# A change to a kernel

A Trainium2 kernel in raw Bass. Each change is traced through the code before it is run; then its result is given, and at the end why.

## The inputs

From the reference program:

~~~python
kernel_name = 'mk_conv_preact_d4_conv_nhwc96_04ac01'
~~~

The reference program's inputs, by name, type and shape:

~~~text
x: float32 [8, 64, 64, 96]
L0_conv_in_proj_w: float32 [384, 96]
L0_conv_conv_w: float32 [192, 1, 3, 3]
L0_conv_conv_b: float32 [192]
L0_conv_x_proj_w: float32 [152, 192]
L0_conv_dt_projs_w: float32 [768, 6]
L0_conv_A_logs: float32 [768, 16]
L0_conv_Ds: float32 [768]
L0_conv_dt_projs_bias: float32 [768]
L0_conv_norm_w: float32 [192]
L0_conv_norm_b: float32 [192]
L0_conv_out_proj_w: float32 [96, 192]
L1_conv_in_proj_w: float32 [384, 96]
L1_conv_conv_w: float32 [192, 1, 3, 3]
L1_conv_conv_b: float32 [192]
L1_conv_x_proj_weight: float32 [4, 38, 192]
L1_conv_dt_projs_weight: float32 [4, 192, 6]
L1_conv_dt_projs_bias: float32 [4, 192]
L1_conv_A_logs: float32 [768, 16]
L1_conv_Ds: float32 [768]
L1_conv_direction_Bs: float32 [4, 16]
L1_conv_pf_w1: float32 [32, 2]
L1_conv_pf_b1: float32 [32]
L1_conv_pf_w2: float32 [4, 32]
L1_conv_pf_b2: float32 [4]
L1_conv_ln_g: float32 [192]
L1_conv_ln_b: float32 [192]
L1_conv_out_proj_w: float32 [96, 192]
L2_conv_in_proj_w: float32 [384, 96]
L2_conv_conv_w: float32 [192, 1, 3, 3]
L2_conv_conv_b: float32 [192]
L2_conv_x_proj_weight: float32 [4, 38, 192]
L2_conv_dt_projs_weight: float32 [4, 192, 6]
L2_conv_dt_projs_bias: float32 [4, 192]
L2_conv_A_logs: float32 [768, 16]
L2_conv_Ds: float32 [768]
L2_conv_ln_gamma: float32 [192]
L2_conv_ln_beta: float32 [192]
L2_conv_out_proj_w: float32 [96, 192]
L3_conv_in_proj_w: float32 [384, 96]
L3_conv_conv_w: float32 [192, 1, 3, 3]
L3_conv_conv_b: float32 [192]
L3_conv_x_proj_weight: float32 [4, 38, 192]
L3_conv_dt_projs_weight: float32 [4, 192, 6]
L3_conv_dt_projs_bias: float32 [4, 192]
L3_conv_A_logs: float32 [768, 16]
L3_conv_Ds: float32 [768]
L3_conv_ln_gamma: float32 [192]
L3_conv_ln_beta: float32 [192]
L3_conv_out_proj_w: float32 [96, 192]
~~~

## The kernel

This version passes the check below. Parts that the changes do not touch are left out, as marked.

~~~python
from contextlib import ExitStack
import numpy as np
import concourse.bass as bass
from concourse import mybir
ALU = mybir.AluOpType
ACT = mybir.ActivationFunctionType
AX_X = mybir.AxisListType.X
F32 = mybir.dt.float32
F32R = mybir.dt.float32r
U32 = mybir.dt.uint32
P = 128
HH = WW = 64
L = HH * WW
DM = 96
DI = 192
DB = DI - P
K = 4
N = 16
R = 6
XD = R + 2 * N
G8 = P // N
UN = DI // G8
UA = P // G8
CH = 1024
NC = L // CH
SL = 512
NS = L // SL
BLK = L // P
RDA = 4
RH = 8
LEAD = 5
Z_AT = (6, 16)
ACT_STEPS = {6: [("soft", 0, 0)], 8: [("split", 2)], 9: [("soft", 0, 1)], 10: [("soft", 0, 2)], 11: [("soft", 0, 3)],
             12: [("soft", 0, 4)], 16: [("soft", 1, 0)], 17: [("soft", 1, 1)], 18: [("soft", 1, 2), ("split", 0)],
             19: [("soft", 1, 3)], 20: [("split", 1)], 21: [("soft", 1, 4)]}
REST_AT, DU_B_AT, OUT_A_AT = (10, 21), 6, 22
POOL_STEPS = {7: [("split", 2)], 10: [("soft", 0, 0)], 12: [("soft", 0, 1)], 14: [("soft", 0, 2)], 15: [("split", 0)],
              18: [("split", 1)], 22: [("soft", 1, 0)], 25: [("soft", 1, 1)]}
CREDIT = 32
PADW = WW + 2
LAYERS = [
# ... lines 42 to 46 left out
def unit_place(t):
    if t < UA:
        return True, t % 4, t // 4
    return False, (t - UA) % 2, (t - UA) // 2
def by_columns(ap):
    return ap.rearrange("p (h w) -> p w h", w=WW)
def span(i, n):
    return slice(i * n, (i + 1) * n) if isinstance(i, int) else bass.ds(i * n, n)
def by_order(spec):
    d = spec["dirs"]
    return list(range(K)) if d[0] == "g" else [d.index(kind) for kind in ("n", "rn", "w", "rw")]
def build(nc, B, layers, t_in, out):
    ctx = ExitStack()
    with ctx:
        def sb(name, shape, dt=F32):
            return ctx.enter_context(nc.sbuf_tensor(name, shape, dt))
        def sem(name):
            return ctx.enter_context(nc.semaphore(name))
        def dram(name, shape):
            return nc.dram_tensor(name, shape, F32, kind="Internal").ap()
# ... lines 67 to 73 left out
        w_in = sb("w_in", [DM, 2 * DI])
# ... lines 75 to 83 left out
        V_D, V_DTB, V_CB, V_G, V_B, V_DS = 0, 4, 8, 9, 10, 13
# ... lines 85 to 98 left out
        SHARED = 36 * CH
        with nc.sbuf_tensor("split_parts", [P, 12 * CH], F32R) as parts:
            pass
        arena = sb("arena", [P, SHARED])
        at = [0]
        def place(n, start=None):
            if start is not None:
                at[0] = start
            a = arena[:, at[0]:at[0] + n]
            at[0] += n
            return a
# ... lines 110 to 126 left out
        xdt = [place(L), place(L)]
        x_in = place(L)
        xn = place(PADW * PADW)
        xn_img = xn[0:DM, :].rearrange("p (h w) -> p h w", w=PADW)
        xdr = [place(L, 6 * L), place(L)]
        tok_x = place(BLK * DI, 2 * L)
        tok_g = [place(BLK * DI, 0)]
        permA, permB = zip(*[(place(L), place(L)) for _ in range(2)])
        xdt_tab = [place(L), place(L)]
        tok_g.append(place(BLK * DI))
        x_all = place(L, 7 * L)
        xg = place(L, 0)
        gates = place(L, 6 * L), place(L, 8 * L)
        sq = [place(2 * SL, 3 * L), place(2 * SL)]
        rs = [place(SL) for _ in range(3)]
        xout = [place(SL) for _ in range(2)]
        yin = [(place(L, 0), place(L)), (place(L), place(L))]
        tok_o = [place(BLK * DI), place(BLK * DI)]
        ytok = [place(BLK * DI, 0)] + [place(BLK * DI) for _ in range(K - 1)]
        xg_tab = place(L)
        gates_tab = place(L, 0), place(L)
        spread = place(4 * 4 * P, 0)
        cw_rows = place(9 * DI, 2048)
        coords = place(K * L, 4096)
        hid = [place(SL), place(SL)]
        logit = [place(4 * P) for _ in range(3)]
        red = [place(P) for _ in range(3)]
        ps = ctx.enter_context(nc.psum_tensor("banks", [P, 8, 512], F32))
        def bank(i, rows=P, cols=512, row0=0):
            return ps[row0:row0 + rows, i, 0:cols]
        ps_dt = ps[:, 0:2, :].rearrange("p a b -> p (a b)")
        ps_du = [ps[:, 2 + 2 * i:4 + 2 * i, :].rearrange("p a b -> p (a b)") for i in range(2)]
        ps_y = ps[:, 6:8, :].rearrange("p a b -> p (a b)")
        class Count:
            def __init__(self, c, m, k):
                self.c, self.m, self.k = (c, m, k) if not isinstance(c, int) else (None, 0, c * m + k)
            def __add__(self, n):
                return Count(self.c, self.m, self.k + n) if self.c is not None else Count(0, 0, self.k + n)
            def __sub__(self, n):
                return self + -n
            def __mul__(self, n):
                return Count(self.c, self.m * n, self.k * n) if self.c is not None else Count(0, 0, self.k * n)
        class Signal:
            def __init__(self, name, per, credit=CREDIT):
                self.h, self.per, self.credit = sem(name), per, credit
            def at(self, gb, n):
                b, g0 = gb
                n = n if isinstance(n, Count) else Count(0, 0, n)
                v = g0 * self.per + n.k + self.credit
                assert v >= 0
                if n.c is not None:
                    v = n.c * n.m + v
                return v if isinstance(b, int) else b * self.per + v
        CHK = K * NC
        CONV_ENDS = [4 * (i // 3) + (1, 2, 4)[i % 3] for i in range(3 * NS // 2)]
        const_in = sem("const_in")
        const_ok = sem("const_ok")
        wts_in = sem("wts_in")
        wts_ok = sem("wts_ok")
        init_dve = sem("init_dve")
        setup_dve = sem("setup_dve")
        setup_exp = sem("setup_exp")
# ... lines 189 to 191 left out
        x_ld = Signal("x_loaded", 16, 0)
# ... lines 193 to 209 left out
        dt_f = Signal("dt_spread", CHK * UN)
        du_f = Signal("du_spread", CHK * UN)
        ex = Signal("decay_ready", CHK * UN)
        dbu = Signal("dbu_ready", CHK * UN)
        sc = Signal("scanned", CHK * UN)
        ca = Signal("carry_kept", CHK * UN)
        pr = Signal("times_c", CHK * UN)
        yq = Signal("y_summed", CHK * 6)
        ev = Signal("y_out", CHK * 2)
        stA = Signal("yA_stored", CHK * 16, 0)
        stB = Signal("yB_stored", CHK * 16, 0)
        z_pe = Signal("z_ready", CHK * 2)
        z_act = Signal("z_taken", CHK * 2)
        sp_a = Signal("softplus_abs", CHK * 2)
        sp_e = Signal("softplus_exp", CHK * 2)
        sp_w = Signal("softplus_one_plus", CHK * 2)
        sp_l = Signal("softplus_log", CHK * 2)
        sp_r = Signal("softplus_rest", CHK * 2)
        sp_s = Signal("softplus_partial", CHK * 2)
        dt_ok = Signal("dt_ready", CHK * 2)
# ... lines 230 to 235 left out
        zz_pe = Signal("gate_summed", 3 * NS // 2)
        zz_act = Signal("gate_ready", 2 * NS)
        mu_pe = Signal("mean_ready", NS)
        yc = Signal("y_centred", NS)
        sq_act = Signal("squares_ready", NS)
        va_pe = Signal("variance_ready", NS)
        ln_act = Signal("log_variance", NS)
        rs_act = Signal("rstd_ready", NS)
        yn = Signal("y_normed", NS)
        af = Signal("y_affine", NS)
        gt = Signal("y_gated", NS)
        op_pe = Signal("out_projected", NS)
        xo = Signal("x_out", NS)
        xo_st = [Signal(f"x_stored{i}", NS // 2 * 16, 0) for i in range(2)]
        tk_pe = Signal("tokens_turned", BLK // 2)
        tk_cp = Signal("tokens_copied", BLK // 2)
        tk_st = Signal("tokens_stored", 4 * 16, 0)
        tg = [Signal(f"tokens_gathered{i}", K // 2 * BLK * 16, 0) for i in range(2)]
        pm_cpA = Signal("gatheredA_copied", K * NS)
        pm_cpB = Signal("gatheredB_copied", K * NS)
        ga_pe = Signal("gatheredA_turned", K * NS)
        gb_pe = Signal("gatheredB_turned", K * NS)
        yt_ld = [Signal(f"scan_y_loaded{i}", 2 * 32, 0) for i in range(2)]
# ... lines 259 to 270 left out
        def reverse(kind):
            return "r" in kind
        def stored(kind):
            return int("w" in kind)
        def place_of(c, kind):
            return c * -1 + (NC - 1) if reverse(kind) else c
        def x_tiles(tab, k):
            return (xs_one, xs_two)[k % 2 if tab else 0]
        def ln_eps(li, rows=P):
            return vecA[0:rows, 11:12] if layers[li]["eps"] == 1e-6 else vecA[0:rows, 12:13]
        def per_layer():
            for i, spec in enumerate(layers):
                yield i, spec, i * B, spec["dirs"][0] == "g"
        def loaded(eng, li, b, c, k):
            s, one = (ld_mix, (2 + 2 * K) * 16) if mixed[li] else (ld_all, 64)
            alike = sum(q == mixed[li] for q in mixed[:li])
            eng.wait_ge(s[k % 2].h, s[k % 2].at((b, alike * B), Count(c, 2 * one, (k // 2 + 1) * one)))
        def nxt(c, k):
            return (c, k + 1) if k < K - 1 else (c + 1, 0)
        def chunks(eng, body):
            with eng.Fori(0, NC - 1) as c:
                for k in range(K):
                    body(c, k, False)
            for k in range(K):
                body(NC - 1, k, k == K - 1)
        def uno(c, k, t):
            return Count(c, K * UN, k * UN + t)
        def cno(c, k):
            return Count(c, K, k)
        def passed(eng):
            eng.sem_inc(step_done[eng], 1)
        def credit(eng, *signals):
            for s in signals:
                eng.sem_inc(s.h, CREDIT)
        @block.sync
        def _(sp):
            sp.wait_ge(init_dve, 1)
            for dst, src in ((ident[:], t_in["c_ident"]), (spread, t_in["c_spread"]), (gather8[:], t_in["c_gather8"]),
                             (mean192[:], t_in["c_mean192"]), (mean3[:], t_in["c_mean3"]), (order[:], t_in["c_order"])):
                sp.dma_start(dst, src).then_inc(const_in, 16)
            for li, spec, g0, tab in per_layer():
                src_x = t_in["x"] if li == 0 else stream[li - 1]
                dst_x = out if li == len(layers) - 1 else stream[li]
                nm = spec["name"] + "_"
                if li:
                    for i in range(2):
                        sp.wait_ge(xo_st[i].h, xo_st[i].at((0, g0), 0))
                loads = [(w_in[:], t_in[nm + "in_proj_w"]),
                         (cw_rows[0:DM, :], t_in[nm + "conv_w"].unsqueeze(0).broadcast_to([DM, 9 * DI])),
                         (w_dt[0:R, :], t_in[nm + spec["dtw"]]), (a_neg[:], t_in[nm + "A_logs"]),
# ... lines 321 to 325 left out
                for j, k in enumerate(by_order(spec)):
                    for dst, rows in ((w_xpA, slice(0, P)), (w_xpB, slice(P, DI))):
                        loads.append((dst[:, j * XD:(j + 1) * XD], t_in[nm + spec["xproj"]][rows, k * XD:(k + 1) * XD]))
                if tab:
                    loads += [(dir_b[R:R + N, :], t_in[nm + "direction_Bs"]),
                              (coords[0:2, :], t_in["c_coords"]),
                              (pf[0:2, 0:32], t_in[nm + "pf_w1"]), (pf[0:32, 32:33], t_in[nm + "pf_b1"]),
                              (pf[0:32, 36:40], t_in[nm + "pf_w2"]),
                              (pf[:, 40:44], t_in[nm + "pf_b2"].unsqueeze(0).broadcast_to([P, K]))]
                for dst, src in loads:
                    sp.dma_start(dst, src).then_inc(wts_in, 16)
                sp.wait_ge(wts_ok, ready[li])
                with sp.Fori(0, B) as b:
                    gb, tb, nb = (b, g0), (b, 0), (b, g0 - B * sum(is_tab[:li]))
                    ld = ld_mix if mixed[li] else ld_all
                    def load(c, k):
                        par = k % 2
                        sp.wait_ge(z_pe.h, z_pe.at(gb, cno(c, k) * 2))
                        passed(sp)
                        kind = spec["dirs"][k]
                        cols = span(place_of(c, kind), CH)
                        sp.dma_start(rank[0:R, :], xd_d[k, 0:R, cols]).then_inc(ld_r.h, 16)
                        sp.wait_ge(ev.h, ev.at(gb, (cno(c, k) - 1) * 2))
                        passed(sp)
                        sp.wait_ge(pr.h, pr.at(gb, (cno(c, k) - 1) * UN))
                        passed(sp)
                        sp.wait_ge(du_ok.h, du_ok.at(gb, cno(c, k) * 2))
                        passed(sp)
                        src, (xA, xB) = k if tab else stored(kind), x_tiles(tab, k)
                        sp.dma_start(xA, xs_d[src, 0:P, cols]).then_inc(ld[par].h, 16)
                        sp.dma_start(xB[0:DB, :], xs_d[src, P:DI, cols]).then_inc(ld[par].h, 16)
                        for dst, row in ((bt[par], R), (ct[par], R + N)):
                            if mixed[li]:
                                for m in range(K):
                                    alike = reverse(spec["dirs"][m]) == reverse(kind)
                                    src = (xd_d if alike else xr_d)[m, row:row + N, cols].unsqueeze(1).broadcast_to([N, G8 // K, CH])
                                    sp.dma_start(dst[m:P:K, :], src).then_inc(ld[par].h, 16)
                            else:
                                src = xd_d[k, row:row + N, cols].unsqueeze(1).broadcast_to([N, G8, CH])
                                sp.dma_start(dst, src).then_inc(ld[par].h, 16)
                    sp.dma_start(x_in[0:DM, :], src_x[b]).then_inc(x_ld.h, 16)
                    if tab:
                        for q in range(4):
                            blocks = slice(q * BLK // 4, (q + 1) * BLK // 4)
                            sp.wait_ge(tk_cp.h, tk_cp.at(tb, (q + 1) * BLK // 8))
                            sp.dma_start(xtok_d.rearrange("(n p) d -> p n d", p=P)[:, blocks, :],
                                         tok_x.rearrange("p (n d) -> p n d", d=DI)[:, blocks, :]).then_inc(tk_st.h, 16)
                        for k in range(K):
                            sp.wait_ge(pm_dve.h, pm_dve.at(gb, k + 1))
                            sp.wait_ge(pm_act.h, pm_act.at(gb, k + 1))
# ... lines 376 to 403 left out
                    def body(c, k, last):
                        if not last:
                            load(*nxt(c, k))
                        if last:
                            sp.wait_ge(lo_ok.h, lo_ok.at(gb, CHK * 3))
                            passed(sp)
                            sp.dma_start(x_all[0:DM, :], src_x[b]).then_inc(x_again.h, 16)
                        if not tab:
                            return
                        cols = span(c, CH)
                        sp.wait_ge(ev.h, ev.at(gb, cno(c, k) * 2 + 1))
                        passed(sp)
                        sp.dma_start(y_d[k, 0:P, cols], yoA).then_inc(stA.h, 16)
                        sp.wait_ge(ev.h, ev.at(gb, cno(c, k) * 2 + 2))
                        passed(sp)
                        sp.dma_start(y_d[k, P:DI, cols], yoB[0:DB, :]).then_inc(stB.h, 16)
                    if tab or mixed[li]:
                        load(0, 0)
# ... lines 422 to 424 left out
                    if tab:
                        sp.wait_ge(stA.h, stA.at(tb, CHK * 16))
                        passed(sp)
                        sp.wait_ge(stB.h, stB.at(tb, CHK * 16))
                        passed(sp)
                        for k in range(K):
# ... lines 431 to 433 left out
                            sp.dma_start(yin[k % 2][1][0:DB, :], y_d[k, P:DI, :]).then_inc(yt_ld[k % 2].h, 16)
                        sp.wait_ge(yt_pe.h, yt_pe.at(tb, K * BLK // 2))
                        for k in range(K):
                            if k == 2:
                                for i in range(2, K):
                                    sp.wait_ge(ys_st[i].h, ys_st[i].at(tb, BLK * 16))
                            sp.wait_ge(ys_st[k].h, ys_st[k].at(tb, BLK * 16))
                            sp.dma_start(ytok[k].rearrange("p (n d) -> p n d", d=DI),
                                         ytok_d[k].rearrange("(n p) d -> p n d", p=P)).then_inc(yr_ld.h, 16)
                    for s in range(NS):
                        sp.wait_ge(xo.h, xo.at(gb, s + 1))
                        passed(sp)
                        sp.dma_start(dst_x[b][:, s * SL:(s + 1) * SL], xout[s % 2][0:DM, :]).then_inc(xo_st[s % 2].h, 16)
            for i in range(2):
                sp.wait_ge(xo_st[i].h, xo_st[i].at((0, len(layers) * B), 0))
        @block.tensor
        def _(pe):
            credit(pe, gn_pe, cv_pe, xp_pe, dt_f, du_f, yq, z_pe, zz_pe, mu_pe, va_pe, op_pe,
                   tk_pe, ga_pe, gb_pe, yt_pe, yb_pe)
            pe.wait_ge(const_ok, 1)
            for li, spec, g0, tab in per_layer():
                if tab:
                    pe.wait_ge(wts_in, 16 * counts[li])
                    for i in range(K * NS):
                        if i >= 2:
                            pe.wait_ge(setup_act, i - 1)
                        pe.matmul(bank(i % 2, 32), pf[0:2, 0:32], coords[0:2, i * SL:(i + 1) * SL],
                                  start=True, stop=True).then_inc(setup_pe, 1)
                        pe.wait_ge(setup_act, i + 1)
                        for q in range(4):
                            blk = 4 * i + q
                            mm = pe.matmul(ps[:, 2, 4 * blk:4 * blk + 4], hid[i % 2][0:32, q * P:(q + 1) * P],
                                           pf[0:32, 36:40], start=True, stop=True)
                        mm.then_inc(setup_pe, 1)
                pe.wait_ge(wts_ok, ready[li])
                with pe.Fori(0, B) as b:
                    gb, tb, nb = (b, g0), (b, 0), (b, g0 - B * sum(is_tab[:li]))
                    for i in range(2):
                        pe.wait_ge(gn_dve.h, gn_dve.at(gb, (9, 12)[i]))
                        pe.matmul(ps[0:DM, i, 0:1], mean3[:], gn_v[:, 3 * i:3 * i + 1], start=True, stop=True).then_inc(gn_pe.h, 1)
                    pe.wait_ge(gn_dve.h, gn_dve.at(gb, 13))
                    rows = SL // WW
                    def conv(i, outs):
                        if i >= 4:
                            pe.wait_ge(cv_act.h, cv_act.at(gb, CONV_ENDS[i - 4]))
                        for tap in range(9):
                            dy, dx = divmod(tap, 3)
                            for p0, m, d0, s in outs:
                                mm = pe.matmul(bank(i % 4, m, SL, p0), w_conv[:, tap * DI + d0:tap * DI + d0 + m],
                                               xn_img[:, s * rows + dy:s * rows + dy + rows, dx:dx + WW],
                                               start=tap == 0, stop=tap == 8)
                        mm.then_inc(cv_pe.h, 1)
                    def xproj(o, s, A, B):
                        i = o * NS + s
                        if i >= 4:
                            pe.wait_ge(xp_dve.h, xp_dve.at(gb, 2 * (i - 3)))
                        out_rows, w = bank(4 + i % 4, 2 * XD), slice(2 * o * XD, 2 * (o + 1) * XD)
                        pe.matmul(out_rows, w_xpA[:, w], A, start=True, stop=False)
                        pe.matmul(out_rows, w_xpB[:, w], B, start=False, stop=True).then_inc(xp_pe.h, 2)
                    def xproj_rows(pair):
                        pe.wait_ge(cv_act.h, cv_act.at(gb, CONV_ENDS[3 * pair + 2]))
                        for s in (2 * pair, 2 * pair + 1):
                            cols = slice(s * SL, (s + 1) * SL)
                            xproj(0, s, xcA[:, cols], xcB[0:DB, cols])
                    def to_tokens(pair):
                        pe.wait_ge(cv_act.h, cv_act.at(gb, CONV_ENDS[3 * pair + 2]))
                        per = BLK // NS
                        for i in range(pair * per, (pair + 1) * per):
                            if i >= 4:
                                pe.wait_ge(tk_cp.h, tk_cp.at(tb, i - 3))
                            for q in range(2):
                                blk = 2 * i + q
                                pe.transpose(ps[:, 4 + i % 4, q * DI:q * DI + P], xcA[:, blk * P:(blk + 1) * P], ident[:])
                                mm = pe.transpose(ps[:, 4 + i % 4, q * DI + P:(q + 1) * DI], xcB[0:DB, blk * P:(blk + 1) * P],
                                                  ident[0:DB, 0:DB])
                            mm.then_inc(tk_pe.h, 1)
                    for pair in range(NS // 2):
                        s = 2 * pair
# ... lines 512 to 524 left out
                    for k in range(K if tab else 0):
# ... lines 526 to 528 left out
                        for m in range(NS):
# ... lines 530 to 536 left out
                            for q in range(4):
                                blk = 4 * m + q
                                mm = pe.transpose(ps[:, m % 2, q * P:(q + 1) * P], tok_g[k % 2][:, blk * DI:blk * DI + P], ident[:])
                            mm.then_inc(ga_pe.h, 1)
                            passed(pe)
                            for q in range(4):
                                blk = 4 * m + q
                                mm = pe.transpose(ps[0:DB, 2 + m % 2, q * P:(q + 1) * P],
                                                  tok_g[k % 2][:, blk * DI + P:(blk + 1) * DI], ident[:])
                            mm.then_inc(gb_pe.h, 1)
                        a, bb = permA[k % 2], permB[k % 2]
                        pe.wait_ge(pm_dve.h, pm_dve.at(gb, k + 1))
                        pe.wait_ge(pm_act.h, pm_act.at(gb, k + 1))
                        for s in range(NS):
# ... lines 551 to 555 left out
                            pe.matmul(o, w_xpB[:, k * XD:(k + 1) * XD], bb[0:DB, s * SL:(s + 1) * SL],
                                      start=False, stop=True).then_inc(xp_pe.h, 1)
                    pe.wait_ge(xp_dve.h, xp_dve.at(gb, K * NS))
                    def z(c, k, half, spread_so_far):
                        if half == 0:
                            pe.wait_ge(ld_r.h, ld_r.at(gb, (cno(c, k) + 1) * 16))
                        d0, m = (0, P) if half == 0 else (P, DB)
                        pe.wait_ge(ex.h, ex.at(gb, spread_so_far))
                        for h in range(2):
                            mm = pe.matmul(ps_dt[0:m, h * SL:(h + 1) * SL], w_dt[:, k * DI + d0:k * DI + d0 + m],
                                           rank[:, h * SL:(h + 1) * SL], start=True, stop=True)
                        mm.then_inc(z_pe.h, 1)
                    def spread_rows(dst, tile, par, group, part):
                        for h in range(2):
                            for j, src in enumerate((hi[tile][par], lo[tile][par])):
                                v = (group * 4 + part) * P
                                mm = pe.matmul(dst[:, h * SL:(h + 1) * SL], spread_r[:, v:v + P],
                                               src[:, h * SL:(h + 1) * SL], start=j == 0, stop=j == 1)
                        return mm
                    def unit(c, k, t, z_before=None):
# ... lines 576 to 581 left out
                        for what in ("dt", "du") if z_before is None else ("du", "dt"):
# ... lines 583 to 587 left out
                            else:
                                pe.wait_ge(sc.h, sc.at(gb, u - 1))
                                spread_rows(ps_du[t % 2], "duA" if first else "mixB", k % 2,
                                            rg if first else 2 + rg, part).then_inc(du_f.h, 1)
                    def quad(c, k, m):
                        pe.wait_ge(pr.h, pr.at(gb, uno(c, k, 4 * m + 4)))
                        if m == 0:
                            pe.wait_ge(ev.h, ev.at(gb, cno(c, k) * 2))
                        if m == 4:
                            pe.wait_ge(ev.h, ev.at(gb, cno(c, k) * 2 + 1))
                        for h in range(2):
                            for t in range(4 * m, 4 * m + 4):
                                _, rg, part = unit_place(t)
                                mm = pe.matmul(ps_y[32 * rg:32 * rg + 32, h * SL:(h + 1) * SL],
                                               gather8[:, part * 32:(part + 1) * 32],
                                               state[t % RH][:, h * SL:(h + 1) * SL], start=part == 0, stop=part == 3)
                        mm.then_inc(yq.h, 1)
                    def body(c, k, last):
                        for t in range(LEAD, UN if last else UN + LEAD):
# ... lines 607 to 626 left out
                    if tab:
                        for i in range(K * BLK // 2):
# ... lines 629 to 635 left out
                            for q in range(2):
                                blk = 2 * m + q
                                pe.transpose(ps[:, i % 4, q * DI:q * DI + P], yin[k % 2][0][:, blk * P:(blk + 1) * P], ident[:])
                                mm = pe.transpose(ps[:, i % 4, q * DI + P:(q + 1) * DI],
                                                  yin[k % 2][1][0:DB, blk * P:(blk + 1) * P], ident[0:DB, 0:DB])
                            mm.then_inc(yt_pe.h, 1)
                        pe.wait_ge(yt_act.h, yt_act.at(tb, K * BLK // 2))
                        pe.wait_ge(yr_ad.h, yr_ad.at(tb, 3))
                        for i in range(2 * NS):
# ... lines 645 to 648 left out
                            for q in range(4):
                                blk = 4 * m + q
                                c0, w = (0, P) if half == 0 else (P, DB)
                                mm = pe.transpose(ps[0:w, i % 4, q * P:(q + 1) * P],
                                                  ytok[0][:, blk * DI + c0:blk * DI + c0 + w], ident[:])
                            mm.then_inc(yb_pe.h, 1)
                        pe.wait_ge(yb_cp.h, yb_cp.at(tb, 2 * NS))
                    pe.wait_ge(xg_ok.h, xg_ok.at(gb, 1))
                    pe.wait_ge(ex.h, ex.at(gb, CHK * UN))
                    xg_now = xg_tab if tab else xg
                    for i in range(3 * NS // 2):
                        pair, j = divmod(i, 3)
                        if i >= 2:
                            pe.wait_ge(zz_act.h, zz_act.at(gb, CONV_ENDS[i - 2]))
                        s = 2 * pair + (j == 1)
                        for p0, m, d0, q in ([(0, P, DI, s)] if j < 2 else [(0, DB, DI + P, s), (DB, DB, DI + P, s + 1)]):
                            mm = pe.matmul(bank(i % 2, m, SL, p0), w_in[:, d0:d0 + m], xg_now[0:DM, q * SL:(q + 1) * SL],
                                           start=True, stop=True)
                        mm.then_inc(zz_pe.h, 1)
                    pe.wait_ge(ev.h, ev.at(gb, CHK * 2))
                    pe.wait_ge(sc.h, sc.at(gb, CHK * UN))
                    for s in range(NS + 3):
                        if s < NS:
                            if s >= 2:
                                pe.wait_ge(yc.h, yc.at(gb, s - 1))
                            cols = slice(s * SL, (s + 1) * SL)
                            pe.matmul(bank(6 + s % 2), mean192[:], y_sum[0][:, cols], start=True, stop=False)
                            pe.matmul(bank(6 + s % 2), mean192[0:DB, :], y_sum[1][0:DB, cols],
                                      start=False, stop=True).then_inc(mu_pe.h, 1)
                        v = s - 1
                        if 0 <= v < NS:
                            pe.wait_ge(sq_act.h, sq_act.at(gb, v + 1))
                            if v >= 2:
                                pe.wait_ge(ln_act.h, ln_act.at(gb, v - 1))
                            pe.matmul(bank(2 + v % 2), mean192[:], sq[v % 2][:, 0:SL], start=True, stop=False)
                            pe.matmul(bank(2 + v % 2), mean192[0:DB, :], sq[v % 2][0:DB, SL:2 * SL],
                                      start=False, stop=True).then_inc(va_pe.h, 1)
                        o = s - 3
                        if 0 <= o < NS:
                            pe.wait_ge(gt.h, gt.at(gb, o + 1))
                            if o >= 2:
                                pe.wait_ge(xo.h, xo.at(gb, o - 1))
                            cols = slice(o * SL, (o + 1) * SL)
                            pe.matmul(bank(4 + o % 2, DM), w_outA[:], y_sum[0][:, cols], start=True, stop=False)
                            pe.matmul(bank(4 + o % 2, DM), w_outB[:], y_sum[1][0:DB, cols],
                                      start=False, stop=True).then_inc(op_pe.h, 1)
                    pe.wait_ge(xo.h, xo.at(gb, NS))
        @block.scalar
        def _(act):
            credit(act, gn_act, cv_act, pm_act, pm_cpB, ys0, ex, ca, z_act, sp_a, sp_e, sp_w, sp_l, hi_ok,
                   zz_act, sq_act, ln_act, rs_act, af, yt_act)
            for li, spec, g0, tab in per_layer():
                act.wait_ge(wts_in, 16 * counts[li])
                act.activation(a_neg[:], a_neg[:], ACT.Exp).then_inc(setup_exp, 1)
                if tab:
                    for i in range(K * NS):
                        act.wait_ge(setup_pe, 2 * i + 1)
                        if i >= 2:
                            act.wait_ge(setup_pe, 2 * (i - 1))
                        act.activation(hid[i % 2][0:32, :], bank(i % 2, 32), ACT.Gelu, bias=pf[0:32, 32:33]).then_inc(setup_act, 1)
                    act.wait_ge(setup_dve, 3)
                    act.activation(logit[1], logit[1], ACT.Exp).then_inc(setup_exp, 1)
                act.wait_ge(wts_ok, ready[li])
                with act.Fori(0, B) as b:
# ... lines 713 to 746 left out
                    def decays(c, k, t):
                        u = uno(c, k, t)
                        act.wait_ge(dt_f.h, dt_f.at(gb, u + 1))
                        act.wait_ge(sc.h, sc.at(gb, u - RDA + 1))
                        act.activation(decay[(t) % RDA], ps_dt, ACT.Exp,
                                       scale=a_neg[:, k * UN + t:k * UN + t + 1]).then_inc(ex.h, 1)
                    def keep(c, k, t):
                        act.wait_ge(sc.h, sc.at(gb, uno(c, k, t) + 1))
                        end = 0 if reverse(spec["dirs"][k]) else CH - 1
                        act.activation(carry[:, k * UN + t:k * UN + t + 1], state[t % RH][:, end:end + 1],
                                       ACT.Copy).then_inc(ca.h, 1)
# ... lines 758 to 781 left out
                    def split(c, k, i):
                        s = (dt_ok, du_ok, du_ok)[i]
                        act.wait_ge(s.h, s.at(gb, cno(c, k) * 2 + (1, 1, 2)[i]))
                        act.activation(hi[("dtA", "duA", "mixB")[i]][k % 2], (rz[0], az[0], rz[1])[i], ACT.Copy).then_inc(hi_ok.h, 1)
# ... lines 786 to 820 left out
                    if tab:
# ... lines 822 to 830 left out
                            ins.then_inc(yt_act.h, 1)
                        act.wait_ge(yb_cp.h, yb_cp.at(tb, 2 * NS))
                    act.wait_ge(pr.h, pr.at(gb, CHK * UN))
                    for i in range(3 * NS // 2):
                        act.wait_ge(zz_pe.h, zz_pe.at(gb, i + 1))
                        pair, j = divmod(i, 3)
                        zA, zB = gates_tab if tab else gates
                        for p0, m, dst, s in ([(0, P, zA, 2 * pair + j)] if j < 2 else
                                              [(q * DB, DB, zB, 2 * pair + q) for q in range(2)]):
                            act.activation(dst[0:m, s * SL:(s + 1) * SL], bank(i % 2, m, SL, p0), ACT.Silu).then_inc(zz_act.h, 1)
                    act.preload_act_table_set("natural_log_exp_and_others")
                    for s in range(NS + 2):
                        if s < NS:
                            act.wait_ge(yc.h, yc.at(gb, s + 1))
                            if s >= 2:
                                act.wait_ge(va_pe.h, va_pe.at(gb, s - 1))
                            cols = slice(s * SL, (s + 1) * SL)
                            act.activation(sq[s % 2][:, 0:SL], y_sum[0][:, cols], ACT.Square)
                            act.activation(sq[s % 2][0:DB, SL:2 * SL], y_sum[1][0:DB, cols], ACT.Square).then_inc(sq_act.h, 1)
                        v = s - 1
                        if 0 <= v < NS:
                            act.wait_ge(va_pe.h, va_pe.at(gb, v + 1))
                            if v >= 3:
                                act.wait_ge(yn.h, yn.at(gb, v - 2))
                            act.activation(rs[v % 3], bank(2 + v % 2), ACT.Ln, bias=ln_eps(li)).then_inc(ln_act.h, 1)
                            act.wait_ge(ln_act.h, ln_act.at(gb, v + 1))
                            act.activation(rs[v % 3], rs[v % 3], ACT.Exp, scale=-0.5).then_inc(rs_act.h, 1)
# ... lines 858 to 866 left out
        def _(dve):
# ... lines 868 to 877 left out
            for li, spec, g0, tab in per_layer():
                dve.wait_ge(wts_in, 16 * counts[li])
                dve.tensor_tensor(w_conv[:].rearrange("p (t d) -> p t d", d=DI),
                                  cw_rows[0:DM, :].rearrange("p (t d) -> p t d", d=DI),
                                  w_in[:, 0:DI].unsqueeze(1).broadcast_to([DM, 9, DI]), ALU.mult).then_inc(wts_ok, 1)
                exps = li + 1 + sum(is_tab[:li])
                dve.wait_ge(setup_exp, exps)
# ... lines 885 to 898 left out
                    dve.tensor_reduce(red[1], lg[1], AX_X, ALU.add).then_inc(setup_dve, 1)
                    dve.wait_ge(setup_dve, 4)
                    dve.reciprocal(red[2], red[1]).then_inc(setup_dve, 1)
                    dve.wait_ge(setup_dve, 5)
                    for k in range(K):
                        dve.tensor_tensor(w_pos[:, k * BLK:(k + 1) * BLK], lg[1][:, k * BLK:(k + 1) * BLK, k],
                                          red[2][:, k * BLK:(k + 1) * BLK], ALU.mult).then_inc(wts_ok, 1)
                with dve.Fori(0, B) as b:
                    gb, tb, nb = (b, g0), (b, 0), (b, g0 - B * sum(is_tab[:li]))
                    dve.wait_ge(x_ld.h, x_ld.at(gb, 16))
                    for s in range(NS):
                        dve.bn_stats(gn_s[:, 6 * s:6 * s + 6], x_in[0:DM, s * SL:(s + 1) * SL]).then_inc(gn_dve.h, 1)
                    dve.wait_ge(gn_dve.h, gn_dve.at(gb, 8))
                    passed(dve)
                    dve.bn_aggr(gn_v[:, 0:2], gn_s[:]).then_inc(gn_dve.h, 1)
                    dve.wait_ge(gn_dve.h, gn_dve.at(gb, 9))
                    dve.wait_ge(gn_pe.h, gn_pe.at(gb, 1))
                    dve.tensor_tensor(gn_v[:, 2:3], gn_v[:, 0:1], ps[0:DM, 0, 0:1], ALU.subtract).then_inc(gn_dve.h, 1)
                    dve.tensor_copy(gn_v[:, 4:5], ps[0:DM, 0, 0:1]).then_inc(gn_dve.h, 1)
# ... lines 918 to 927 left out
                    if tab:
                        for k in range(K):
# ... lines 930 to 933 left out
                            for m in range(NS):
                                dve.wait_ge(ga_pe.h, ga_pe.at(tb, k * NS + m + 1))
                                dve.tensor_copy(permA[k % 2][:, m * SL:(m + 1) * SL], bank(m % 2)).then_inc(pm_cpA.h, 1)
                            dve.wait_ge(pm_cpA.h, pm_cpA.at(tb, (k + 1) * NS))
                            dve.sem_inc(pm_dve.h, 1)
# ... lines 939 to 959 left out
                    def unit(c, k, t):
# ... lines 961 to 970 left out
                        dve.tensor_tensor_scan(state[t % RH][:, way], decay[t % RDA][:, way], ps_du[t % 2][:, way], carry[:, col:col + 1],
                                               ALU.mult, ALU.add).then_inc(sc.h, 1)
                    def out_y(c, k, half):
                        n, m, kind = cno(c, k), (P, DB)[half], spec["dirs"][k]
# ... lines 975 to 987 left out
                    def rest(c, k, half):
                        n, m = cno(c, k) * 2 + half, (P, DB)[half]
                        dve.wait_ge(sp_w.h, sp_w.at(gb, n + 1))
                        dve.scalar_tensor_tensor(az[half][0:m, :], wz[0:m, :], -1.0, az[half][0:m, :], ALU.add, ALU.subtract).then_inc(sp_r.h, 1)
                    def du_b(c, k):
                        dve.wait_ge(dt_ok.h, dt_ok.at(gb, cno(c, k) * 2 + 2))
                        loaded(dve, li, b, c, k)
                        dve.tensor_tensor(rz[1][DB:P, :], rz[1][0:DB, :], x_tiles(tab, k)[1][0:DB, :], ALU.mult).then_inc(du_ok.h, 1)
                    def norm_again(dst):
                        dve.wait_ge(x_again.h, x_again.at(gb, 16))
                        dve.wait_ge(du_f.h, du_f.at(gb, (CHK - 1) * UN))
                        dve.tensor_scalar(dst[0:DM, :], x_all[0:DM, :], gn_v[:, 4:5], gn_v[:, 7:8],
                                          ALU.subtract, ALU.mult).then_inc(xg_ok.h, 1)
                    def body(c, k, last):
                        for t in range(LEAD, UN if last else UN + LEAD):
# ... lines 1003 to 1013 left out
                            if t == OUT_A_AT:
                                out_y(c, k, 0)
                            if last and t == 16 and not tab:
                                norm_again(xg)
                        out_y(c, k, 1)
                    rest(0, 0, 0)
                    rest(0, 0, 1)
                    for t in range(LEAD):
                        unit(0, 0, t)
                    chunks(dve, body)
                    if tab:
                        dve.wait_ge(yr_ld.h, yr_ld.at(tb, K * 16))
                        norm_again(xg_tab)
                        dve.tensor_tensor(ytok[0], ytok[0], ytok[1], ALU.add).then_inc(yr_ad.h, 1)
                        dve.tensor_tensor(ytok[2], ytok[2], ytok[3], ALU.add).then_inc(yr_ad.h, 1)
                        dve.wait_ge(yr_ad.h, yr_ad.at(tb, 2))
                        dve.tensor_tensor(ytok[0], ytok[0], ytok[2], ALU.add).then_inc(yr_ad.h, 1)
                        dve.wait_ge(yr_ad.h, yr_ad.at(tb, 3))
                        for i in range(2 * NS):
                            m, half = divmod(i, 2)
                            w = (P, DB)[half]
                            dve.wait_ge(yb_pe.h, yb_pe.at(tb, i + 1))
                            dve.tensor_copy(y_sum[half][0:w, m * SL:(m + 1) * SL], bank(i % 4, w)).then_inc(yb_cp.h, 1)
                    dve.wait_ge(ev.h, ev.at(gb, CHK * 2))
                    for s in range(NS + 4):
                        if s < NS:
                            dve.wait_ge(mu_pe.h, mu_pe.at(gb, s + 1))
                            cols = slice(s * SL, (s + 1) * SL)
                            for m, yy in ((P, y_sum[0]), (DB, y_sum[1])):
                                ins = dve.tensor_tensor(yy[0:m, cols], yy[0:m, cols], bank(6 + s % 2, m), ALU.subtract)
                            ins.then_inc(yc.h, 1)
                        v = s - 2
# ... lines 1046 to 1052 left out
                        if 0 <= o < NS:
                            dve.wait_ge(op_pe.h, op_pe.at(gb, o + 1))
                            dve.wait_ge(xo_st[o % 2].h, xo_st[o % 2].at(gb, o // 2 * 16))
                            dve.tensor_tensor(xout[o % 2][0:DM, :], x_all[0:DM, o * SL:(o + 1) * SL], bank(4 + o % 2, DM), ALU.add).then_inc(xo.h, 1)
        @block.gpsimd
        def _(pool):
            credit(pool, xz, pr, sp_s, dt_ok, du_ok, lo_ok, gt)
            pool.wait_ge(const_in, 96)
            for li, spec, g0, tab in per_layer():
                pool.wait_ge(wts_ok, ready[li])
                with pool.Fori(0, B) as b:
# ... lines 1064 to 1079 left out
                    def unit(c, k, t):
                        pool.wait_ge(ca.h, ca.at(gb, uno(c, k, t) + 1))
                        pool.tensor_tensor(state[t % RH], state[t % RH], ct[k % 2], ALU.mult).then_inc(pr.h, 1)
                    def soft(c, k, half, step):
                        m, n = (P, DB)[half], cno(c, k) * 2 + half
# ... lines 1085 to 1095 left out
                    def split(c, k, i):
                        tile = ("dtA", "duA", "mixB")[i]
                        pool.wait_ge(hi_ok.h, hi_ok.at(gb, cno(c, k) * 3 + i + 1))
                        pool.tensor_tensor(lo[tile][k % 2], (rz[0], az[0], rz[1])[i], hi[tile][k % 2].bitcast(F32),
                                           ALU.subtract).then_inc(lo_ok.h, 1)
                    def body(c, k, last):
                        for t in range(LEAD, UN if last else UN + LEAD):
                            if t < UN:
                                unit(c, k, t)
                            else:
                                unit(*nxt(c, k), t - UN)
                            for what, *args in POOL_STEPS.get(t, ()):
                                if args == [2]:
                                    split(c, k, 2)
                                elif not last:
                                    (soft if what == "soft" else split)(*nxt(c, k), *args)
# ... lines 1112 to 1128 left out
                    for s in range(NS):
                        pool.wait_ge(af.h, af.at(gb, s + 1))
                        pool.wait_ge(zz_act.h, zz_act.at(gb, 2 * NS))
                        cols = slice(s * SL, (s + 1) * SL)
                        for m, yy, zz in zip((P, DB), y_sum, gates_tab if tab else gates):
# ... lines 1134 to 1197 left out
def kernel(**inputs):
# ... lines 1199 to 1202 left out
    for name, a in {**{n: laid_out(n, v) for n, v in inputs.items()}, **constants()}.items():
        arrays["in_" + name] = a
        t_in[name] = nc.dram_tensor("in_" + name, a.shape, mybir.dt.from_np(a.dtype), kind="ExternalInput").ap()
    B = arrays["in_x"].shape[0]
    out = nc.dram_tensor("out_x", [B, DM, L], F32, kind="ExternalOutput").ap()
# ... lines 1208 to 1211 left out
~~~

## The check

Each version is built for the chip and then run in the instruction-level simulator with its race detector on. The run must end, and the outputs must be finite and agree with the reference within bounds. A version can fail by a data race, a semaphore race, a deadlock, NaN or inf, wrong values, a read of memory that it has not written, or a refusal by the build. The simulator fills memory that was never written with NaN and refuses most reads of bytes that still belong to an earlier tile.

## Change 1, to the kernel above

~~~diff
--- before.py
+++ after.py
@@ -136,15 +136,15 @@
         tok_g.append(place(BLK * DI))
         x_all = place(L, 7 * L)
         xg = place(L, 0)
-        gates = place(L, 6 * L), place(L, 8 * L)
+        gates = place(L), place(L)
         sq = [place(2 * SL, 3 * L), place(2 * SL)]
         rs = [place(SL) for _ in range(3)]
         xout = [place(SL) for _ in range(2)]
         yin = [(place(L, 0), place(L)), (place(L), place(L))]
         tok_o = [place(BLK * DI), place(BLK * DI)]
         ytok = [place(BLK * DI, 0)] + [place(BLK * DI) for _ in range(K - 1)]
+        gates_tab = place(L, 0), place(L)
         xg_tab = place(L)
-        gates_tab = place(L, 0), place(L)
         spread = place(4 * 4 * P, 0)
         cw_rows = place(9 * DI, 2048)
         coords = place(K * L, 4096)
@@ -176,7 +176,7 @@
                 assert v >= 0
                 if n.c is not None:
                     v = n.c * n.m + v
-                return v if isinstance(b, int) else b * self.per + v
+                return b * self.per + v
         CHK = K * NC
         CONV_ENDS = [4 * (i // 3) + (1, 2, 4)[i % 3] for i in range(3 * NS // 2)]
         const_in = sem("const_in")
@@ -335,7 +335,9 @@
                 for dst, src in loads:
                     sp.dma_start(dst, src).then_inc(wts_in, 16)
                 sp.wait_ge(wts_ok, ready[li])
-                with sp.Fori(0, B) as b:
+                def x_of(b):
+                    sp.dma_start(x_in[0:DM, :], src_x[b]).then_inc(x_ld.h, 16)
+                def element(b, last_one):
                     gb, tb, nb = (b, g0), (b, 0), (b, g0 - B * sum(is_tab[:li]))
                     ld = ld_mix if mixed[li] else ld_all
                     def load(c, k):
@@ -363,7 +365,6 @@
                             else:
                                 src = xd_d[k, row:row + N, cols].unsqueeze(1).broadcast_to([N, G8, CH])
                                 sp.dma_start(dst, src).then_inc(ld[par].h, 16)
-                    sp.dma_start(x_in[0:DM, :], src_x[b]).then_inc(x_ld.h, 16)
                     if tab:
                         for q in range(4):
                             blocks = slice(q * BLK // 4, (q + 1) * BLK // 4)
@@ -440,10 +441,19 @@
                             sp.wait_ge(ys_st[k].h, ys_st[k].at(tb, BLK * 16))
                             sp.dma_start(ytok[k].rearrange("p (n d) -> p n d", d=DI),
                                          ytok_d[k].rearrange("(n p) d -> p n d", p=P)).then_inc(yr_ld.h, 16)
+                    if not last_one:
+                        sp.wait_ge(pr.h, pr.at(gb, CHK * UN))
+                        passed(sp)
+                        x_of(b + 1)
                     for s in range(NS):
                         sp.wait_ge(xo.h, xo.at(gb, s + 1))
                         passed(sp)
                         sp.dma_start(dst_x[b][:, s * SL:(s + 1) * SL], xout[s % 2][0:DM, :]).then_inc(xo_st[s % 2].h, 16)
+                x_of(0)
+                if B > 1:
+                    with sp.Fori(0, B - 1) as b:
+                        element(b, False)
+                element(B - 1, True)
             for i in range(2):
                 sp.wait_ge(xo_st[i].h, xo_st[i].at((0, len(layers) * B), 0))
         @block.tensor
@@ -658,11 +668,13 @@
                     xg_now = xg_tab if tab else xg
                     for i in range(3 * NS // 2):
                         pair, j = divmod(i, 3)
-                        if i >= 2:
-                            pe.wait_ge(zz_act.h, zz_act.at(gb, CONV_ENDS[i - 2]))
+                        if i == 2:
+                            pe.wait_ge(sc.h, sc.at(gb, CHK * UN - 1))
+                        if i >= 4:
+                            pe.wait_ge(zz_act.h, zz_act.at(gb, CONV_ENDS[i - 4]))
                         s = 2 * pair + (j == 1)
                         for p0, m, d0, q in ([(0, P, DI, s)] if j < 2 else [(0, DB, DI + P, s), (DB, DB, DI + P, s + 1)]):
-                            mm = pe.matmul(bank(i % 2, m, SL, p0), w_in[:, d0:d0 + m], xg_now[0:DM, q * SL:(q + 1) * SL],
+                            mm = pe.matmul(bank(i % 4, m, SL, p0), w_in[:, d0:d0 + m], xg_now[0:DM, q * SL:(q + 1) * SL],
                                            start=True, stop=True)
                         mm.then_inc(zz_pe.h, 1)
                     pe.wait_ge(ev.h, ev.at(gb, CHK * 2))
@@ -677,6 +689,8 @@
                                       start=False, stop=True).then_inc(mu_pe.h, 1)
                         v = s - 1
                         if 0 <= v < NS:
+                            if v == 0:
+                                pe.wait_ge(zz_act.h, zz_act.at(gb, 2 * NS))
                             pe.wait_ge(sq_act.h, sq_act.at(gb, v + 1))
                             if v >= 2:
                                 pe.wait_ge(ln_act.h, ln_act.at(gb, v - 1))
@@ -837,7 +851,7 @@
                         zA, zB = gates_tab if tab else gates
                         for p0, m, dst, s in ([(0, P, zA, 2 * pair + j)] if j < 2 else
                                               [(q * DB, DB, zB, 2 * pair + q) for q in range(2)]):
-                            act.activation(dst[0:m, s * SL:(s + 1) * SL], bank(i % 2, m, SL, p0), ACT.Silu).then_inc(zz_act.h, 1)
+                            act.activation(dst[0:m, s * SL:(s + 1) * SL], bank(i % 4, m, SL, p0), ACT.Silu).then_inc(zz_act.h, 1)
                     act.preload_act_table_set("natural_log_exp_and_others")
                     for s in range(NS + 2):
                         if s < NS:
@@ -1023,12 +1037,12 @@
                     chunks(dve, body)
                     if tab:
                         dve.wait_ge(yr_ld.h, yr_ld.at(tb, K * 16))
-                        norm_again(xg_tab)
                         dve.tensor_tensor(ytok[0], ytok[0], ytok[1], ALU.add).then_inc(yr_ad.h, 1)
                         dve.tensor_tensor(ytok[2], ytok[2], ytok[3], ALU.add).then_inc(yr_ad.h, 1)
                         dve.wait_ge(yr_ad.h, yr_ad.at(tb, 2))
                         dve.tensor_tensor(ytok[0], ytok[0], ytok[2], ALU.add).then_inc(yr_ad.h, 1)
                         dve.wait_ge(yr_ad.h, yr_ad.at(tb, 3))
+                        norm_again(xg_tab)
                         for i in range(2 * NS):
                             m, half = divmod(i, 2)
                             w = (P, DB)[half]
~~~

### Trace

1. The hunks, in order.
- `gates` moves to `place(L), place(L)` after `xg`. `gates_tab` is placed before `xg_tab`, so `xg_tab` also moves.
- `Signal.at` returns `b * self.per + v` for an integer `b` too.
- SP: the `Fori(0, B)` body becomes `element(b, last_one)`, run in a loop to B-1 and then once with `B - 1`.
- SP: the `x_in` load becomes `x_of(b)`. It is issued for 0 before the loop and for b+1 after a wait on `pr`.
- PE gate matmuls use banks 0 to 3 instead of 0 and 1, with changed waits on `sc` and `zz_act`. PE variance gains a wait on `zz_act`.
- ACT Silu reads `bank(i % 4)`.
- DVE: `norm_again(xg_tab)` moves behind the three additions.

2. Addresses, in fp32 columns with L = 4096. `xg` is 0..4096, so `gates` becomes 4096..8192 and 8192..12288. `sq` starts at 3L = 12288, directly behind. `rs` is 14336..15872 and `xout` is 15872..16896. No overlap arises inside this group. `x_all` is 28672..32768, also clear. `gates_tab` stays 0..8192 and `xg_tab` becomes 8192..12288, which meets neither `sq` nor `x_all`.

3. What else lives in L..3L when Silu writes there? `split_parts` covers 12*CH = 12288 columns and is freed just before `arena`. Three tiles, two parities and hi/lo make 12 chunks, so the range appears to hold `hi`/`lo`. Their placement is in left-out lines. ACT writes after `act.wait_ge(pr.h, pr.at(gb, CHK * UN))`. The last `pr` needs `ca`, which needs `sc` of the last scan, which needs every `du_f` spread. The gate matmul behind `zz_pe` also comes after all spreads in PE program order, and matmuls complete in order per the Trainium skill's TensorE page. Pool wrote `lo` before its last product. The `hi`/`lo` use is finished.

4. Could the gates overwrite `xg` while PE still reads it? `xg` ends at 4096 and `gates` begins there. They are disjoint. In the table layer `gates_tab` ends at 8192, where `xg_tab` begins.

5. `xg_tab` at 8192..12288 lies in `ytok[1]` (6144..12288), as BLK*DI = 6144. Is `ytok[1]` dead at the write? The first addition reads it; `norm_again` now follows `dve.wait_ge(yr_ad.h, yr_ad.at(tb, 3))`, which counts that addition. The sum is in `ytok[0]`, 0..6144, untouched. PE reads `xg_tab` after `xg_ok`. Had the call stayed in its old place, it would have destroyed `ytok[1]`; the move is the closing change. `gates_tab` over `ytok[0]` is covered by the ACT wait on `yb_cp` at 2*NS.

6. `Signal.at`: for (0, g0) the new result adds 0, so the old integer uses keep their values. For b = B-1, the term (B-1)*per is now present. With B = 2 and `x_ld`, the DVE wait for element 1 is 32 plus 16 per element of earlier layers, and two loads per layer supply it. `loaded` passes `(b, alike * B)` and keeps its loop form on the consumers. The unrolled last SP element issues the same increments as a loop trip, apart from those of the `not last_one` branch.

7. Trips of `x_of`: element 0 is loaded before the loop; trip b loads b+1; the last element loads none. That makes B loads in total, indices 0..B-1. With B = 1 the loop is skipped. In later layers `x_of(0)` stands behind the `xo_st` waits and reads a finished `stream`. DVE meets its `x_ld` wait for b before `pr` of b can complete, so the early increment cannot satisfy an older wait.

8. Deadlock? SP waits for `pr` at CHK*UN before the output stores. Pool's products need loads already issued inside `body`, plus `ca`, which does not need `xo`. In the table branch the stores of y and the reloads come before the wait. The `xo` stores follow, and nothing in the prefetch needs them.

9. Which bytes does the prefetch overwrite? `x_in` follows two `place(L)` after left-out lines, so its start is not printed. Candidates can be weighed: at 4L it would hit `xout[1]` (16384..16896). The changes clear `gates` and `xg_tab` from 6L..7L, and `tok_o` and `x_all` meet at 7L, so 6L..7L fits the change. This remains an inference.

10. At 6L..7L in the table layer: `tok_o[1]` is 22528..28672 and overlaps. Its DRAM stores are waited for by `ys_st[k]` at BLK*16 for every k before the `ytok` loads, hence before `x_of`. `ytok` ends at 24576 = 6L. The region is clear for the prefetch.

11. At 6L..7L in the other layers, chunks 24..28 of the scan storage are reused. After the last `pr`, what can still read? Pool has finished `ct` and `state` as multiplicand. PE's last `quad` may still read `state`, and DVE's `out_y(c, k, 1)` is still to come. The old `gates[0]` at 6L was written by ACT without any wait on that last `ev`, so data of `out_y` should not be there. The old write did however stand behind `zz_pe`, hence behind the quads, while the SP wait has only `pr`. If `state` lay in chunks 24..28, the DMA would race with PE. Its placement is left out. Twelve chunks of hi/lo, four of decay and eight of state would end at 24, leaving `xs_one` and one `bt`/`ct` pair for 24..28, for which `pr` is the right wait. Printed lines show no overlap.

12. After the prefetch, who writes 6L..7L before DVE's `bn_stats`? The visible tail writes `sq`, `rs`, `xout`, `gates`, `y_sum` and, in the table layer, `ytok` and `xg_tab`; none of the arena ones is there. Pool's start of an element (the `xz` work) is left out. Should it use `x_ld` as a stand-in for the finished tail, it would now run early. No printed line shows that.

13. Gate banks. i = 0, 1 use banks 0, 1 behind `ex` at CHK*UN. i = 2 uses bank 2, part of `ps_du[0]`, last read by scan t = 22; `sc` at CHK*UN - 1 counts exactly that scan. Scan t = 23 reads banks 4, 5. i = 3 uses bank 3 behind the same wait. i = 4 waits `CONV_ENDS[0]` = 1, i = 6 waits `CONV_ENDS[2]` = 4 (both halves), and i = 11 waits `CONV_ENDS[7]` = 10. Each is the last Silu of the bank's earlier user. ACT reads the same `i % 4`. In the table layer the `yb_cp` wait at 2*NS frees banks 0 to 3.

14. Variance writes banks 2 and 3 from v = 0, behind `zz_act` at 2*NS = 16, which is all Silus. Mean uses 6, 7 and projection uses 4, 5, unchanged. The next element's mean3 matmul into banks 0 and 1 follows `xo` at NS, which implies `gt`, which waits for all Silus.

15. Weighing: no certain fault is visible. The riskiest new access is the early DMA into `x_in`, closed by `sp.wait_ge(pr.h, pr.at(gb, CHK * UN))` if `state` lies elsewhere. The gate banks and the relocated `xg_tab` close on printed lines. The forecast is a pass; a data race over `x_in` would be the first alternative.

Verdict before the run: it passes the check (chance of passing: 75 in 100).

### Result

The version failed with a data race.

~~~text
RaceCondition: Single-core race (core 0)
WRITE(arena) without proper synchronization with prior op READ(arena) that updates x_stored1 to 64, but this WRITE only waited on x_stored1 >= 48. The prior op is SDMA packets on HWDGE queue of SP (qSPDynamicHW) engines 0,1,2,3,4,5,6,7,8,9,10,11,12,13,14,15 (#128 on engine 0).
Prior Instruction I-485 :  SP DMACopy out=[dt.float32@stream0_set:R[SP_tmp_483][[4096, 96], [1, 512]], R64[SP_bcreg1_lo:SP_bcreg1_hi]] in=[dt.float32@arena_set+16384:[[36864, 96], [1, 512]], R64[SP_bcreg1_lo:SP_bcreg1_hi]] queue=qSPDynamicHW mode=Copy oob_is_err=True cce_op=AluOpType.bypass single_packet=False ant_dge_precooked=True  update:S[x_stored1]+=16
Current Instruction I-28870 : DVE TensorCopy out=[dt.float32@arena_set+16384:[[36864, 76], [1, 512]]] in=[dt.float32@banks_set+2048:[[4096, 76], [1, 512]]]  update:S[xproj_copied]+=2
~~~

## Trying a fix

The READ is SP's store of `xout[1]` (column 16384) into `stream0`; its increment takes `x_stored1` to 64, the fourth odd store of element 0. The WRITE is DVE's `xproj_copied` copy of a later element to the same columns, likely `xdt[0]`. DVE's last wait was `o // 2 * 16` at `o` = 7, so 48. Before the change the next `x_in` load followed the stores on SP's queue, so on each ring its writes came after their reads, and DVE's `x_ld` wait covered them. `x_of(b + 1)`, now before the stores, removed that order. The repair counts all earlier stores of both parities, 64 per element, since `xout[0]` shares the slip. Beside the `x_ld` wait it precedes everything DVE's statistics release, table copies over `xout` included.

~~~diff
--- before.py
+++ after.py
@@ -921,4 +921,6 @@
                     gb, tb, nb = (b, g0), (b, 0), (b, g0 - B * sum(is_tab[:li]))
                     dve.wait_ge(x_ld.h, x_ld.at(gb, 16))
+                    for i in range(2):
+                        dve.wait_ge(xo_st[i].h, xo_st[i].at(gb, 0))
                     for s in range(NS):
                         dve.bn_stats(gn_s[:, 6 * s:6 * s + 6], x_in[0:DM, s * SL:(s + 1) * SL]).then_inc(gn_dve.h, 1)
~~~

`xo_st[i].at(gb, 0)` is 64 times the number of finished elements, so element 1 waits for 64 on both semaphores before `bn_stats` and all that follows it. SP issues those stores after `xo` alone, so no cycle arises, and later increments follow this wait through `xo`. The prefetch stays early. The remaining risk is another left-out reader or writer that used `x_ld` as a sign of a finished tail, above all in the table layer. Chance of passing: 83 in 100.

The patched version passed the check.

The pass bears out the missing wait. The patched version was not run on a chip. It is a cure: real completion waits, with the prefetch kept in its early place. They give up the overlap of the next element's `bn_stats` with the last stores, although the reported copy comes later. That this copy fills `xdt[0]` is a guess at a left-out line. The wait for i = 0 was not tested alone. SP's stores do not follow `xo` alone, as the fix says: in program order they also stand behind the `pr` wait of the same element. That wait needs nothing from the next element, so there is still no cycle.

## Why change 1 failed

The Trainium skill's DMA page says that a later completion on an engine guarantees that earlier descriptors of its queue have finished reading. Both the stores and the `x_in` load move 96 partitions, which use all 16 engines, so the old order held on a chip too; the new one is absent. Normalisation and convolution in between make actual corruption unlikely, not impossible (not run).

The trace in hindsight. Step 12 went wrong. It asked only who writes 6L..7L and whether Pool uses `x_ld` "as a stand-in for the finished tail". DVE visibly does, with `dve.wait_ge(x_ld.h, x_ld.at(gb, 16))`, and no step listed what that wait had implied while the load stood behind the stores.

The printed code gives `xout` at 15872..16896 and DVE waits on `xo_st` that reach only 48 of 64. On SP the only printed full-count waits come between layers and at the very end. The copy's own line is left out, so its address comes from the message. Step 9 noticed that 4L meets `xout[1]`, but tested only `x_in` against it and not the two `xdt` tiles placed before it, which lie at 4L..6L if `x_in` is at 6L.

Step 7 checked counts and old waits for `x_ld`, not the order that the increment carried. Step 15's alternative, a race over `x_in` itself, is not what was reported; the patched version keeps the prefetch in place and passes. Step 13's gate-bank counts recount correctly and are not blamed.

To carry over. When a DMA load is moved ahead of stores on the same queue, list every engine that waits on the load's semaphore and check whether that wait was also its only proof that those stores had read their buffers.
